# A change to a kernel

A Trainium2 kernel in raw Bass for eight cores. Each change is traced through the code before it is run; then its result is given, and at the end why.

## The inputs

From the reference program:

~~~python
kernel_name = 'mk_recurrent_d1_jaxref_1024_a8fac0'
~~~

The reference program's inputs, by name, type and shape, before any split over the cores:

~~~text
L0_attn_hidden_states: float32 [16, 2048, 1024]
L0_attn_x0_mu: float32 [1024]
L0_attn_x0_w: float32 [160, 1024]
L0_attn_x2_w: float32 [1024, 160]
L0_attn_x_bias: float32 [5, 1024]
L0_attn_r_w: float32 [512, 1024]
L0_attn_w_w1: float32 [64, 1024]
L0_attn_w_w2: float32 [512, 64]
L0_attn_w_b2: float32 [512]
L0_attn_k_w: float32 [512, 1024]
L0_attn_v_w: float32 [1024, 1024]
L0_attn_g_w: float32 [1024, 1024]
L0_attn_bonus: float32 [4, 128]
L0_attn_gn_w: float32 [1024]
L0_attn_gn_b: float32 [1024]
L0_attn_o_w: float32 [1024, 1024]
L0_ffn_w_gate: int32 [3072, 1024]
L0_ffn_w_up: int32 [3072, 1024]
L0_ffn_w_down: int32 [1024, 3072]
~~~

## The kernel

This version passes the check below. Parts that the changes do not touch are left out, as marked.

~~~python
import numpy as np
import concourse.bass as bass
import concourse.mybir as mybir
from concourse.bass_utils import run_bass_kernel_spmd
F32 = mybir.dt.float32
BF16 = mybir.dt.bfloat16
I32 = mybir.dt.int32
U8 = mybir.dt.uint8
AF = mybir.ActivationFunctionType
ALU = mybir.AluOpType
AX = mybir.AxisListType
B, L, D = 16, 2048, 1024
NCORES = 8
SPC = B // NCORES
T = 512
NMT = L // T
NST = T // 128
NC = D // 128
KD, VD, NH, DK, DV, CH = 512, 1024, 4, 128, 256, 32
GLR, LR, HHID = 64, 32, 3072
NHC = HHID // 128
EPS = 1e-5
INV127 = 1.0 / 127.0
NCH = T // CH
W33 = NCH * 33
def host_consts():
    t = np.arange(128)
    sel = np.tile((t[:, None] < t[None, :]).astype(np.uint8), (1, NH))
    sm = np.ones((128, NCH, 33), np.float32)
    sm[:, :, 0] = 0.0
    return {"c_ident": np.eye(128, dtype=np.float32), "c_sel": sel,
            "c_smask": sm.reshape(128, W33)}
IR, IW, IK, IV, IG = 0, 1, 2, 3, 4
X0_ORDER = [IW, IR, IK, IV, IG, IW, IW, IW]
def host_weights(inp):
    d = {}
    def lhsT_tiles(w):
        o, i = w.shape
        return np.ascontiguousarray(w.T.reshape(i // 128, 128, o).transpose(1, 0, 2))
    def halves(w):
        return np.stack([lhsT_tiles(w[0:512]), lhsT_tiles(w[512:1024])])
# ... lines 42 to 69 left out
    wd = np.asarray(inp["L0_ffn_w_down"])
    gu = np.stack([wg.reshape(NHC, 128, NC, 128).transpose(0, 3, 2, 1),
                   wu.reshape(NHC, 128, NC, 128).transpose(0, 3, 2, 1)], axis=2)
    d["w_gu"] = np.ascontiguousarray(gu)
    d["w_fd"] = np.ascontiguousarray(
        wd.T.reshape(NHC, 128, 2, 512).transpose(2, 1, 0, 3))
    return d
WSHAPES = {
# ... lines 78 to 83 left out
    "w_gnw": ([128, D], F32), "w_gnb": ([128, D], F32),
    "w_x0mu": ([128, NC], F32),
    "w_gu": ([NHC, 128, 2, NC, 128], I32), "w_fd": ([2, 128, NHC, 512], I32),
    "c_ident": ([128, 128], F32), "c_sel": ([128, NH * 128], U8),
    "c_smask": ([128, W33], F32),
}
N_MT = SPC * NMT
LAST = N_MT - 1
NGU = 4
RING = ["r", "k", "v0", "v1", "g0", "g1", "o0", "o1"]
LAST_CAST_GU = [3 if h < NGU else 2 + (h + h // 4) % 4 for h in range(NHC)]
LAST_CAST_RING = [3, 3, 3, 3, 4, 4, 1, 1]
LAST_CAST_WD = [[0, 0, 0, 0], [0, 0, 0, 0]]
LAST_CAST = 5
MIX_POS = {IW: 0, IR: 1, IK: 2, IV: 3, IG: 4}
XIN_SLOT = {IW: 0, IR: 1, IK: 0, IV: 1, IG: 0}
def tally(uses):
    casts = plain = kept = 0
    for i, last in uses:
        if i <= last:
            casts += 1
            kept += i == last
        else:
            plain += 1
    return casts, plain, kept
def gu_counts(it, hc):
    return tally([(i, LAST_CAST_GU[h]) for i in range(it + 1)
                  for h in range(hc % NGU, NHC, NGU) if (i, h) <= (it, hc)])
def ring_counts(it, j):
    return tally([(i, LAST_CAST_RING[h]) for i in range(it + 1)
                  for h in range(j % 4, 8, 4) if (i, h) <= (it, j)])
def wd_counts(it, half, g):
    return tally([(i, LAST_CAST_WD[h][g]) for i in range(it + 1)
                  for h in range(2) if (i, h) <= (it, half)])
def build_program():
    nc = bass.Bass("TRN2", target_bir_lowering=False)
    x_d = nc.dram_tensor("x", [SPC, L, D], F32, kind="ExternalInput").ap()
    out_d = nc.dram_tensor("out", [SPC, L, D], F32, kind="ExternalOutput").ap()
    wdr = {n: nc.dram_tensor(n, shp, dt, kind="ExternalInput").ap()
           for n, (shp, dt) in WSHAPES.items()}
    kept_gu = nc.dram_tensor("kept_gu", [NHC, 128, 2, NC, 128], BF16).ap()
    kept_ring = nc.dram_tensor("kept_ring", [8, 128, NC, 512], BF16).ap()
    kept_wd = nc.dram_tensor("kept_wd", [2, 4, 128, 6, 512], BF16).ap()
    ring_src = [wdr["w_r"], wdr["w_k"], wdr["w_v"][0], wdr["w_v"][1],
                wdr["w_g"][0], wdr["w_g"][1], wdr["w_o"][0], wdr["w_o"][1]]
    A = nc.alloc_sbuf_tensor
    sb_ring = A("sb_ring", [128, 4, NC, 512], BF16)
    sb_wx0 = A("sb_wx0", [128, NC, 256], BF16)
    sb_ww1 = A("sb_ww1", [128, NC, GLR], BF16)
# ... lines 133 to 141 left out
    sb_smask = A("sb_smask", [128, W33], BF16)
    sb_wd = A("sb_wd", [128, NHC, 512], BF16)
    sb_gu = A("sb_gu", [128, NGU, 2, NC, 128], BF16)
    sb_hall = A("sb_hall", [128, NHC, T], BF16)
    sb_xnT = A("sb_xnT", [128, NC, T], BF16)
    sb_dT = A("sb_dT", [128, NC, T], BF16)
# ... lines 148 to 204 left out
    PB = [nc.alloc_psum_tensor("PB%d" % i, [128, 512], F32) for i in range(8)]
    GB = [PB[0], PB[2]]
    UB = [PB[1], PB[3]]
    PM = PB[4:8]
# ... lines 209 to 214 left out
    sems = {}
    def S(name):
        if name not in sems:
            sems[name] = nc.alloc_semaphore(name)
        return sems[name]
    (d_id, d_cst, d_x0w, d_x2w, d_w2c, d_gn) = (
        S("d_" + n) for n in ("id", "cst", "x0w", "x2w", "w2c", "gn"))
    d_x = [S("d_x0"), S("d_x1")]
    d_res = [S("d_res%d" % t) for t in range(NST)]
    d_out = [S("d_out%d" % t) for t in range(NST)]
    d_gu = [S("d_gu%d" % i) for i in range(NGU)]
    d_ring = [S("d_ring%d" % i) for i in range(4)]
    d_wd = [S("d_wd%d" % i) for i in range(4)]
    l_gu = [S("l_gu%d" % i) for i in range(NGU)]
    l_ring = [S("l_ring%d" % i) for i in range(4)]
    l_wd = [S("l_wd%d" % i) for i in range(4)]
    k_gu = [S("k_gu%d" % i) for i in range(NGU)]
    k_ring = [S("k_ring%d" % i) for i in range(4)]
    k_wd = [S("k_wd%d" % i) for i in range(4)]
    (a_stat, a_x5, a_silu, a_h1, a_q, a_k, a_we, a_exE, a_exI, a_exS, a_dd,
     a_v, a_g, a_D, a_ksT, a_ogT) = (S("a_" + n) for n in (
         "stat", "x5", "silu", "h1", "q", "k", "we", "exE", "exI", "exS", "dd",
         "v", "g", "D", "ksT", "ogT"))
    (v_init, v_xnt, v_xnT, v_xin0, v_mx, v_xin, v_h, v_qk, v_dg, v_scan, v_suf,
     v_fac, v_S, v_o, v_sel, v_bn, v_og, v_sg, v_out) = (
         S("v_" + n) for n in (
             "init", "xnt", "xnT", "xin0", "mx", "xin", "h", "qk", "dg", "scan",
             "suf", "fac", "S", "o", "sel", "bn", "og", "sg", "out"))
    (t_xn, t_gu, t_x0, t_mx, t_w1, t_r, t_k, t_w2, t_dg, t_v, t_g, t_mt, t_ks,
     t_ow, t_wd, t_D, t_og, t_O) = (S("t_" + n) for n in (
         "xn", "gu", "x0", "mx", "w1", "r", "k", "w2", "dg", "v", "g", "mt",
         "ks", "ow", "wd", "D", "og", "O"))
# ... lines 247 to 254 left out
        def _(e):
            for s_ in all_sems[0::5]:
                e.sem_clear(s_)
        @pre.gpsimd
        def _(e):
            for s_ in all_sems[1::5]:
                e.sem_clear(s_)
        @pre.scalar
        def _(e):
            for s_ in all_sems[2::5]:
                e.sem_clear(s_)
        @pre.vector
        def _(e):
            for s_ in all_sems[3::5]:
                e.sem_clear(s_)
        @pre.tensor
        def _(e):
            for s_ in all_sems[4::5]:
                e.sem_clear(s_)
    def tok(it, t):
        s, m = divmod(it, NMT)
        return s, slice(m * T + t * 128, m * T + (t + 1) * 128)
    def out_banks(it, t):
        return PB[2:4] if it == LAST and t == 2 else P_o
    def d_unit(u):
        return (u % 4, u // 4)
    def sync_program(e):
        def load_x(it, j):
            n = 4 * it + j
            s, ts = tok(it, j)
            if it == 0:
                e.dma_start(x_first[j], x_d[s, ts, :]).then_inc(
                    d_x[j] if j < 2 else d_xp[j - 2], 16)
                return
            if j < 2:
                e.wait_ge(t_v, 8 * it)
            else:
                e.wait_ge(v_xnt, n - 1)
            e.dma_start(x_ln[j % 2], x_d[s, ts, :]).then_inc(d_x[j % 2], 16)
        def load_res(it, t):
            s, ts = tok(it, t)
            if t < 2:
                e.wait_ge(t_g, 8 * (it + 1))
            else:
                e.wait_ge(t_D, 8 * it + 5)
            e.dma_start(res[t], x_d[s, ts, :]).then_inc(d_res[t], 16)
        def store_out(it, t):
            s, ts = tok(it, t)
            e.wait_ge(v_out, 4 * it + t + 1)
            if it == LAST and t == 3:
                e.dma_start(out_d[s, ts, 0:512], res[t][:, 0:512]
                            ).then_inc(d_out[t], 16)
                e.wait_ge(v_out, 4 * it + t + 2)
                e.dma_start(out_d[s, ts, 512:1024], res[t][:, 512:1024]
                            ).then_inc(d_out[t], 16)
                return
            e.dma_start(out_d[s, ts, :], res[t]).then_inc(d_out[t], 16)
        def replicate_x5(it, n):
            if n == IG:
                e.wait_ge(t_mx, 10 * it + 2 * MIX_POS[IR] + 2)
            else:
                e.wait_ge(a_x5, it + 1)
            for j in range(4):
                e.dma_start(x5_rep[n][32 * j:32 * j + 32, :], x5_src[n]
                            ).then_inc(d_rep[n], 16)
        def keep_gu(it, hc):
            if it != LAST_CAST_GU[hc]:
                return
            e.wait_ge(d_gu[hc % NGU], 16 * gu_counts(it, hc)[0])
            e.dma_start(kept_gu[hc], sb_gu[:, hc % NGU]
                        ).then_inc(k_gu[hc % NGU], 16)
        def keep_ring(it, j):
            if it != LAST_CAST_RING[j]:
                return
            e.wait_ge(d_ring[j % 4], 32 * ring_counts(it, j)[0])
            e.dma_start(kept_ring[j], sb_ring[:, j % 4]
                        ).then_inc(k_ring[j % 4], 16)
        def keep_wd(it, half, g):
            if it != LAST_CAST_WD[half][g]:
                return
            e.wait_ge(d_wd[g], 32 * wd_counts(it, half, g)[0])
            e.dma_start(kept_wd[half, g], sb_wd[:, 6 * g:6 * g + 6, :]
                        ).then_inc(k_wd[g], 16)
        for j in range(NST):
            load_x(0, j)
        e.dma_start(sb_x0mu[:], wdr["w_x0mu"]).then_inc(d_cst, 16)
        e.dma_start(sb_xb[:], wdr["w_xb"]).then_inc(d_cst, 16)
        e.dma_start(sb_sel[:], wdr["c_sel"]).then_inc(d_cst, 16)
        for it in range(N_MT):
            nxt = it + 1 < N_MT
            keep_gu(it, 4)
            keep_gu(it, 5)
            replicate_x5(it, IR)
            replicate_x5(it, IK)
            replicate_x5(it, IV)
# ... lines 350 to 360 left out
            for hc in range(17, 22):
                keep_gu(it, hc)
            if nxt:
                load_x(it + 1, 0)
                load_x(it + 1, 1)
            keep_ring(it, 5)
            keep_gu(it, 22)
            keep_gu(it, 23)
            load_res(it, 0)
            load_res(it, 1)
            if nxt:
                load_x(it + 1, 2)
            for g in range(4):
                keep_wd(it, 0, g)
            if nxt:
                load_x(it + 1, 3)
            keep_ring(it, 6)
            keep_ring(it, 7)
            if nxt:
                for hc in range(4):
                    keep_gu(it + 1, hc)
            load_res(it, 2)
            load_res(it, 3)
            store_out(it, 0)
            for g in range(4):
                keep_wd(it, 1, g)
            store_out(it, 1)
            if nxt:
                keep_ring(it + 1, 0)
                keep_ring(it + 1, 1)
            store_out(it, 2)
            store_out(it, 3)
        for t in range(NST):
            e.wait_ge(d_out[t], 16 * (N_MT + t // 3))
    def pool_program(e):
        def cast_gu(it, hc):
            if it > LAST_CAST_GU[hc]:
                return
            n = it * NHC + hc
            sl = hc % NGU
            if n >= NGU:
                e.wait_ge(t_gu, n - NGU + 1)
                kept = gu_counts(*divmod(n - NGU, NHC))[2]
                if kept:
                    e.wait_ge(k_gu[sl], 16 * kept)
            e.dma_start(sb_gu[:, sl], wdr["w_gu"][hc],
                        max_dma_last_dim=8192).then_inc(d_gu[sl], 16)
        def cast_ring(it, j, p):
            if it > LAST_CAST_RING[j]:
                return
            sl = j % 4
            if p:
                e.dma_start(sb_ring[:, sl, 4:8], ring_src[j][:, 4:8],
                            max_dma_last_dim=8192).then_inc(d_ring[sl], 16)
                return
            if j < 2 and it:
                e.wait_ge(t_g, 8 * it - 4 + 4 * j)
            elif j < 4 and it:
                e.wait_ge(t_O, 4 * it)
            elif j == 4:
                e.wait_ge(t_r, it + 1)
            elif j == 5:
                e.wait_ge(t_k, it + 1)
            elif j >= 6:
                e.wait_ge(t_v, 8 * it + 4 * (j - 5))
            kept = ring_counts(it, j)[2] - (it == LAST_CAST_RING[j])
            if kept:
                e.wait_ge(k_ring[sl], 16 * kept)
            e.dma_start(sb_ring[:, sl, 0:4], ring_src[j][:, 0:4],
                        max_dma_last_dim=8192).then_inc(d_ring[sl], 16)
        def cast_wd(it, half, g, p):
            if it > LAST_CAST_WD[half][g]:
                return
            c0 = 6 * g + 3 * p
            if p:
                e.dma_start(sb_wd[:, c0:c0 + 3, :],
                            wdr["w_fd"][half, :, c0:c0 + 3, :],
                            max_dma_last_dim=8192).then_inc(d_wd[g], 16)
                return
            k = 2 * it + half
            if k:
                if g < 3:
                    e.wait_ge(t_wd, 3 * (k - 1) + g + 1)
                else:
                    e.wait_ge(t_D, 4 * k)
            kept = wd_counts(it, half, g)[2] - (it == LAST_CAST_WD[half][g])
            if kept:
                e.wait_ge(k_wd[g], 16 * kept)
            e.dma_start(sb_wd[:, c0:c0 + 3, :],
                        wdr["w_fd"][half, :, c0:c0 + 3, :],
                        max_dma_last_dim=8192).then_inc(d_wd[g], 16)
        def ln_rstd(it, j):
            n = 4 * it + j
            st = sb_ls[:, j, :]
            lr = sb_lr[:, j, :]
            if it == 0 and j % 2 == 0:
                e.wait_ge(v_lbn, j // 2 + 1)
                e.tensor_scalar(out=lr[:, 3:4], in0=lr[:, 1:2], scalar1=EPS,
                                scalar2=None, op0=ALU.add).then_inc(p_var, 1)
                e.wait_ge(p_var, n + 1)
                e.tensor_tensor(out=lr[:, 4:5], in0=lr[:, 3:4],
                                in1=sb_mh[:, 0:1], op=ALU.pow).then_inc(p_ln, 1)
                return
            stats = n - 1 if it else j // 2 + 1
            e.wait_ge(a_stat, stats)
            if it:
                e.wait_ge(v_xnt, n - 3)
            e.tensor_scalar(out=lr[:, 0:1], in0=st[:, 0:1], scalar1=1.0 / D,
                            scalar2=None, op0=ALU.mult)
            e.tensor_scalar(out=lr[:, 1:2], in0=st[:, 1:2], scalar1=1.0 / D,
                            scalar2=EPS, op0=ALU.mult, op1=ALU.add
                            ).then_inc(p_mean, 1)
            e.wait_ge(p_mean, stats)
            e.tensor_tensor(out=lr[:, 2:3], in0=lr[:, 0:1], in1=lr[:, 0:1],
                            op=ALU.mult).then_inc(p_msq, 1)
            e.wait_ge(p_msq, stats)
            e.tensor_tensor(out=lr[:, 3:4], in0=lr[:, 1:2], in1=lr[:, 2:3],
                            op=ALU.subtract).then_inc(p_var, 1)
            e.wait_ge(p_var, n + 1)
            e.tensor_tensor(out=lr[:, 4:5], in0=lr[:, 3:4], in1=sb_mh[:, 0:1],
                            op=ALU.pow).then_inc(p_ln, 1)
        def gn_rstd(it, t):
            n = 4 * it + t
            e.wait_ge(v_bn, n + 1)
            if n:
                e.wait_ge(v_og, n)
            e.tensor_scalar(out=sb_ve[:], in0=sb_mv[:, :, 1], scalar1=EPS,
                            scalar2=None, op0=ALU.add).then_inc(p_ve, 1)
            e.wait_ge(p_ve, n + 1)
            e.tensor_tensor(out=sb_rs[:], in0=sb_ve[:], in1=sb_mh[:],
                            op=ALU.pow).then_inc(p_gn, 1)
        e.memset(sb_mh[:], -0.5).then_inc(p_init, 1)
        e.dma_start(sb_id[:], wdr["c_ident"]).then_inc(d_id, 16)
        ln_rstd(0, 0)
        cast_gu(0, 0)
        cast_gu(0, 1)
        ln_rstd(0, 1)
        e.dma_start(sb_wx0[:], wdr["w_x0"]).then_inc(d_x0w, 16)
        ln_rstd(0, 2)
        e.dma_start(sb_wx2[:], wdr["w_x2"]).then_inc(d_x2w, 16)
        cast_gu(0, 2)
        ln_rstd(0, 3)
        e.dma_start(sb_ww1[:], wdr["w_w1"]).then_inc(d_x2w, 16)
        cast_gu(0, 3)
        cast_ring(0, 0, 0)
        cast_ring(0, 0, 1)
        cast_gu(0, 4)
        cast_gu(0, 5)
        e.dma_start(sb_ww2[:], wdr["w_w2"]).then_inc(d_w2c, 16)
        e.dma_start(sb_u[:], wdr["w_u"]).then_inc(d_w2c, 16)
        e.dma_start(sb_smask[:], wdr["c_smask"]).then_inc(d_w2c, 16)
        cast_gu(0, 6)
        cast_gu(0, 7)
# ... lines 514 to 523 left out
        cast_gu(0, 14)
        cast_ring(0, 3, 0)
        cast_gu(0, 15)
        cast_ring(0, 3, 1)
        cast_gu(0, 16)
        cast_ring(0, 4, 0)
        cast_gu(0, 17)
        cast_gu(0, 18)
        cast_ring(0, 4, 1)
        e.dma_start(sb_gnw[:], wdr["w_gnw"]).then_inc(d_gn, 16)
        e.dma_start(sb_gnb[:], wdr["w_gnb"]).then_inc(d_gn, 16)
        cast_gu(0, 19)
        cast_wd(0, 0, 0, 0)
        cast_gu(0, 20)
        cast_ring(0, 5, 0)
        cast_gu(0, 21)
        cast_gu(0, 22)
        cast_ring(0, 5, 1)
        cast_gu(0, 23)
        cast_wd(0, 0, 0, 1)
        for g in range(1, 4):
            cast_wd(0, 0, g, 0)
            cast_wd(0, 0, g, 1)
        for it in range(N_MT):
            nxt = it + 1 < N_MT
            if it:
                for hc in range(4, 8):
                    cast_gu(it, hc)
                for j in range(2, 6):
                    for p in range(2):
                        cast_ring(it, j, p)
                        cast_gu(it, 4 * j + 2 * p)
                        cast_gu(it, 4 * j + 2 * p + 1)
            else:
                for j in (6, 7):
                    cast_ring(0, j, 0)
                    cast_ring(0, j, 1)
            if it == 1:
                for j in (6, 7):
                    cast_ring(1, j, 0)
                    cast_ring(1, j, 1)
            if nxt:
                ln_rstd(it + 1, 0)
                if it:
                    for hc in range(4):
                        cast_gu(it + 1, hc)
            for t in range(NST):
                if nxt and t < 3:
                    ln_rstd(it + 1, t + 1)
                gn_rstd(it, t)
                if t == 1:
                    for g in range(4):
                        cast_wd(it, 1, g, 0)
                        cast_wd(it, 1, g, 1)
                if t == 2 and it == 0:
                    for hc in range(4):
                        cast_gu(1, hc)
                if t == 2 and nxt:
                    for j in (0, 1):
                        cast_ring(it + 1, j, 0)
                        cast_ring(it + 1, j, 1)
    def scalar_program(e):
        def load_gu(it, hc):
            if it >= N_MT or it <= LAST_CAST_GU[hc]:
                return
            sl = hc % NGU
            kept = gu_counts(it, hc)[2]
            if it <= LAST_CAST + 1:
                e.wait_ge(k_gu[sl], 16 * kept)
            e.dma_start(sb_gu[:, sl], kept_gu[hc]).then_inc(l_gu[sl], 16)
        def load_ring(it, j):
            if it >= N_MT or it <= LAST_CAST_RING[j]:
                return
            sl = j % 4
            kept = ring_counts(it, j)[2]
            if it <= LAST_CAST + 1:
                e.wait_ge(k_ring[sl], 16 * kept)
            e.dma_start(sb_ring[:, sl], kept_ring[j]).then_inc(l_ring[sl], 16)
        def load_wd(it, half, g):
            if it >= N_MT or it <= LAST_CAST_WD[half][g]:
                return
            k = 2 * it + half
            if g < 3:
                e.wait_ge(t_wd, 3 * (k - 1) + g + 1)
            if it <= LAST_CAST + 1:
                e.wait_ge(k_wd[g], 16 * wd_counts(it, half, g)[2])
            e.dma_start(sb_wd[:, 6 * g:6 * g + 6, :], kept_wd[half, g]
                        ).then_inc(l_wd[g], 16)
        def ln_stat(it, j):
            n = 4 * it + j
            if it:
                src = x_ln[j % 2]
                e.wait_ge(d_x[j % 2], 16 * (n // 2))
                e.wait_ge(p_ln, n - 3)
                e.wait_ge(v_h, NHC * it)
            else:
                src = x_first[j]
                e.wait_ge(d_x[1] if j == 1 else d_xp[1], 16)
            e.drain()
            e.activation(out=junk, in_=src, func=AF.Copy,
                         bias=0.0, scale=1.0, accum_out=sb_ls[:, j, 0:1])
            e.drain()
            e.activation(out=junk, in_=src, func=AF.Square,
                         accum_out=sb_ls[:, j, 1:2]).then_inc(a_stat, 1)
        def silu_gu(it, hc):
            p = hc % 2
            n = it * NHC + hc
            e.wait_ge(t_gu, n + 1)
            if n >= 2:
                e.wait_ge(v_h, n - 1)
            e.activation(out=sb_scr[:, p, :], in_=GB[p][:], func=AF.Silu,
                         bias=0.0, scale=INV127).then_inc(a_silu, 1)
            load_gu(*divmod(n + NGU, NHC))
        def silu_down(it, u):
            t, half = d_unit(u)
            e.wait_ge(t_D, 8 * it + u + 1)
            if u == 0 and it:
                e.wait_ge(v_sg, 4 * it)
            e.activation(out=gff[:, t * D + half * 512:t * D + half * 512 + 512],
                         in_=PB[u % 2][:], func=AF.Silu, bias=0.0, scale=INV127
                         ).then_inc(a_D, 1)
        def copy_ksT(it, t):
            e.wait_ge(t_ks, 4 * it + t + 1)
            e.activation(out=sb_ksT[:].rearrange("p h t -> p (h t)"),
                         in_=P_tr[:, 0:512], func=AF.Copy, bias=0.0, scale=1.0
                         ).then_inc(a_ksT, 1)
        def copy_ogT(it, t):
            n = 4 * it + t
            e.wait_ge(t_og, n + 1)
            if n:
                e.wait_ge(t_O, n)
            e.activation(out=sb_ogT[:].rearrange("p c t -> p (c t)"), in_=P_og,
                         func=AF.Copy, bias=0.0, scale=1.0).then_inc(a_ogT, 1)
# ... lines 657 to 697 left out
        silu_gu(0, 1)
        for it in range(N_MT):
            nxt = it + 1 < N_MT
            e.wait_ge(t_x0, it + 1)
            e.activation(out=sb_x5[:, 0, :], in_=PM[2][:], func=AF.Tanh)
# ... lines 703 to 736 left out
            for half in range(2):
                for t in range(NST):
                    e.wait_ge(t_v, 8 * it + 4 * half + t + 1)
                    if half == 0 and t == 0 and it:
                        e.wait_ge(v_o, 4 * it)
                    e.activation(out=sb_v[:, t, half * 512:half * 512 + 512],
# ... lines 743 to 748 left out
            for hc in range(19, 24):
                silu_gu(it, hc)
                if hc in (20, 22):
                    load_ring(it, hc // 2 - 4)
            if nxt:
                ln_stat(it + 1, 0)
            for half in range(2):
                if half == 1:
                    copy_ksT(it, 0)
                for t in range(NST):
                    e.wait_ge(t_g, 8 * it + 4 * half + t + 1)
                    e.activation(out=sb_gate[:, t, half * 512:half * 512 + 512],
                                 in_=PM[t][:], func=AF.Silu).then_inc(a_g, 1)
                load_ring(it + 1, half)
            for t in range(NST):
                if nxt and t < 3:
                    ln_stat(it + 1, t + 1)
                if t >= 2:
# ... lines 767 to 784 left out
    def vector_program(e):
        def make_h(it, hc):
            p = hc % 2
            n = it * NHC + hc
            e.wait_ge(a_silu, n + 1)
            if hc == 0 and it:
                e.wait_ge(t_D, 8 * it)
            e.scalar_tensor_tensor(out=sb_hall[:, hc, :], in0=UB[p][:],
                                   scalar=INV127, in1=sb_scr[:, p, :],
                                   op0=ALU.mult, op1=ALU.mult).then_inc(v_h, 1)
        def ln_xnt(it, j):
            n = 4 * it + j
            e.wait_ge(p_ln, n + 1)
            if n >= 2:
                e.wait_ge(t_xn, n - 1)
            e.tensor_scalar(out=xnt[j % 2],
                            in0=x_ln[j % 2] if it else x_first[j],
                            scalar1=sb_lr[:, j, 0:1], op0=ALU.subtract,
                            scalar2=sb_lr[:, j, 4:5], op1=ALU.mult
                            ).then_inc(v_xnt, 1)
        def copy_xnT(it, j):
            n = 4 * it + j
            e.wait_ge(t_xn, n + 1)
            if j == 0 and it:
                e.wait_ge(t_gu, NHC * it)
            e.tensor_copy(out=sb_xnT[:, :, j * 128:(j + 1) * 128],
                          in_=P_tr.rearrange("p (c t) -> p c t", c=NC)
                          ).then_inc(v_xnT, 1)
# ... lines 813 to 835 left out
        def mix_half(it, n, half):
# ... lines 837 to 839 left out
            if half == 0:
                if n == IW:
                    if it:
                        e.wait_ge(t_g, 8 * it)
                        e.wait_ge(d_out[0], 16 * it)
                        e.wait_ge(d_out[1], 16 * it)
# ... lines 846 to 859 left out
        def mix_sum(it, n):
            p = XIN_SLOT[n]
            e.drain()
            e.tensor_tensor(out=sb_xin[:, p], in0=sb_xin[:, p], in1=sb_xnT[:],
                            op=ALU.add).then_inc(v_xin, 1)
        def bcast(g):
            return g.unsqueeze(2).broadcast_to([128, NH * NCH, CH])
        def chunks(x):
            return x[:].rearrange("p h (c j) -> p (h c) j", j=CH)
        def flat(x):
            return x[:].rearrange("p h t -> p (h t)")
        def qk_product(it):
            e.wait_ge(a_q, 4 * it + 4)
            e.wait_ge(a_k, 4 * it + 4)
            if it:
                e.wait_ge(t_mt, 4 * it)
            e.tensor_tensor(out=flat(sb_x64), in0=flat(sb_q), in1=flat(sb_k),
                            op=ALU.mult).then_inc(v_qk, 1)
        def clear_pads(it):
            e.memset(sb_wc[:, :, :, 0:1], 0.0)
        def copy_diag(it):
            e.wait_ge(t_dg, it + 1)
            e.tensor_copy(out=sb_diag[:], in_=PM[3][:, 0:16]).then_inc(v_dg, 1)
# ... lines 883 to 928 left out
            def half_blocks(x, half):
                return x[:].rearrange("p h (b f j) -> p (h b) f j", f=2, j=64
                                      )[:, :, half, :].rearrange(
                                          "p b (c j) -> p b c j", j=CH)
# ... lines 933 to 945 left out
        def select_scores(it, t):
            e.wait_ge(t_mt, 4 * it + t + 1)
            if it == 0 and t == 0:
                e.wait_ge(d_cst, 48)
            e.copy_predicated(out=sb_mt[:].rearrange("p h t -> p (h t)"),
                              mask=sb_sel[:], data=P_mt[:]).then_inc(v_sel, 1)
        def update_state(it, t):
            e.wait_ge(t_ow, 4 * it + t + 1)
            for h in range(NH):
                e.scalar_tensor_tensor(
                    out=sb_S[:, h, :], in0=sb_S[:, h, :],
                    scalar=sb_GS[:, 4 * h + t:4 * h + t + 1],
                    in1=P_w[h // 2][:, 256 * (h % 2):256 * (h % 2) + 256],
                    op0=ALU.mult, op1=ALU.add)
            e.drain()
            e.tensor_copy(out=sb_Sb[:].rearrange("p h v -> p (h v)"),
                          in_=sb_S[:].rearrange("p h v -> p (h v)")
                          ).then_inc(v_S, 1)
        def evac_o(it, t):
            for h in range(NH):
                i = e.scalar_tensor_tensor(
                    out=o_sb[:, 256 * h:256 * h + 256],
                    in0=sb_v[:, t, 256 * h:256 * h + 256],
                    scalar=sb_diag[:, 4 * t + h:4 * t + h + 1],
                    in1=P_o[h // 2][:, 256 * (h % 2):256 * (h % 2) + 256],
                    op0=ALU.mult, op1=ALU.add)
            i.then_inc(v_o, 1)
# ... lines 973 to 1038 left out
        def first_stat(j):
            e.wait_ge(d_x[j] if j < 2 else d_xp[j - 2], 16)
            e.bn_stats(out=sb_bs[:, 2 * (j % 2), :], in_=x_first[j][:, 0:512])
            e.bn_stats(out=sb_bs[:, 2 * (j % 2) + 1, :],
                       in_=x_first[j][:, 512:1024])
            e.drain()
            e.bn_aggr(out=sb_lr[:, j, 0:2],
                      in_=sb_bs[:, 2 * (j % 2):2 * (j % 2) + 2, :].rearrange(
                          "p a b -> p (a b)")).then_inc(v_lbn, 1)
# ... lines 1048 to 1054 left out
        make_h(0, 1)
        for it in range(N_MT):
            nxt = it + 1 < N_MT
            mix_half(it, IW, 0)
            make_h(it, 2)
# ... lines 1060 to 1096 left out
            make_h(it, 23)
            if nxt:
                ln_xnt(it + 1, 0)
            select_scores(it, 0)
            for t in range(NST):
                update_state(it, t)
                evac_o(it, t)
                if nxt:
                    copy_xnT(it + 1, t)
                if t < 3:
                    select_scores(it, t + 1)
                group_norm(it, t)
                if nxt and t < 3:
                    ln_xnt(it + 1, t + 1)
                if t >= 2:
                    output(it, t - 2)
            if nxt:
                shift_and_xin0(it + 1)
                make_h(it + 1, 0)
            output(it, 2)
            if nxt:
                make_h(it + 1, 1)
            output(it, 3)
    def tensor_program(e):
        def xn_transpose(it, j):
# ... lines 1122 to 1125 left out
            if it:
                e.wait_ge(a_ksT, 4 * (it - 1) + j + 1)
            elif j >= 2:
                e.wait_ge(v_xnT, n - 1)
            dst = P_tr if it else P_first[j % 2]
            for c in range(NC):
                i = e.transpose(dst[:, c * 128:(c + 1) * 128],
                                xnt[j % 2][:, c * 128:(c + 1) * 128], sb_id[:])
            i.then_inc(t_xn, 1)
        def gate_up(it, hc):
            p = hc % 2
            n = it * NHC + hc
            sl = n % NGU
            casts, plain, _ = gu_counts(it, hc)
            if it <= LAST_CAST_GU[hc]:
                e.wait_ge(d_gu[sl], 16 * casts)
            else:
                e.wait_ge(l_gu[sl], 16 * plain)
            if hc < 2:
                e.wait_ge(v_xnT, 4 * (it + 1))
                if it:
                    e.wait_ge(a_D, 8 * it - 1)
                    e.wait_ge(v_sel, 4 * it)
            else:
                e.wait_ge(v_h, n - 1)
            for c in range(NC):
                e.matmul(GB[p][:], sb_gu[:, sl, 0, c, :], sb_xnT[:, c, :],
                         start=(c == 0), stop=(c == NC - 1))
            if hc == 0 and it:
                e.wait_ge(a_D, 8 * it)
            for c in range(NC):
                i = e.matmul(UB[p][:], sb_gu[:, sl, 1, c, :], sb_xnT[:, c, :],
                             start=(c == 0), stop=(c == NC - 1))
            i.then_inc(t_gu, 1)
        def wait_ring(it, j):
            casts, plain, _ = ring_counts(it, j)
            if it <= LAST_CAST_RING[j]:
                e.wait_ge(d_ring[j % 4], 32 * casts)
            else:
                e.wait_ge(l_ring[j % 4], 16 * plain)
        def wait_wd(it, half, g):
            casts, plain, _ = wd_counts(it, half, g)
            if it <= LAST_CAST_WD[half][g]:
                e.wait_ge(d_wd[g], 32 * casts)
            else:
                e.wait_ge(l_wd[g], 16 * plain)
        def mix_round(it, n, half):
            if half:
                e.wait_ge(v_mx, 40 * it + 8 * MIX_POS[n] + 4)
            elif n != IW:
                e.wait_ge(d_rep[n], 64 * (it + 1))
            for j in range(4):
                if n == IW:
                    x5 = sb_x5[32 * j:32 * j + 32, min(j, 1), :]
                else:
                    x5 = x5_rep[n][32 * j:32 * j + 32, :]
                i = e.matmul(PM[j][:], sb_wx2[32 * j:32 * j + 32, n, half, :],
                             x5, start=True, stop=True,
                             tile_position=(32 * j, 0))
            i.then_inc(t_mx, 1)
        def wait_xin(it, n):
            e.wait_ge(v_xin, 5 * it + MIX_POS[n] + 1)
        def scores(it, t):
            if t == 0:
                e.wait_ge(v_fac, it + 1)
                e.wait_ge(v_h, NHC * (it + 1))
            else:
                e.wait_ge(v_sel, 4 * it + t)
            b = 128 * t
            for h in range(NH):
                o0 = 128 * h
                for c in range(4):
                    q0 = b + 32 * c
                    e.matmul(P_mt[32 * c:32 * c + 32, o0 + 32 * c:o0 + 32 * c + 32],
                             sb_ke[:, h, q0:q0 + 32], sb_q[:, h, q0:q0 + 32],
                             start=True, stop=True, tile_position=(0, 32 * c),
                             skip_group_check=True)
                for c in (0, 2):
                    q0 = b + 32 * c
                    e.matmul(P_mt[32 * c:32 * c + 32,
                                  o0 + 32 * c + 32:o0 + 32 * c + 64],
                             sb_k[:, h, q0:q0 + 32], sb_q[:, h, q0 + 32:q0 + 64],
                             start=True, stop=True, tile_position=(0, 32 * c),
                             skip_group_check=True)
                i = e.matmul(P_mt[0:64, o0 + 64:o0 + 128],
                             sb_x64[:, h, b:b + 64], sb_x64[:, h, b + 64:b + 128],
                             start=True, stop=True, tile_position=(0, 0),
                             skip_group_check=True)
            i.then_inc(t_mt, 1)
        def ks_transpose(it, t):
            if t == 0:
                e.wait_ge(v_h, NHC * (it + 1))
            elif it + 1 < N_MT:
                e.wait_ge(v_xnT, 4 * (it + 1) + t)
            else:
                e.wait_ge(a_ksT, 4 * it + t)
            for h in range(NH):
                i = e.transpose(P_tr[:, h * 128:(h + 1) * 128],
                                sb_ks[:, h, 128 * t:128 * t + 128], sb_id[:])
            i.then_inc(t_ks, 1)
        def out_and_kv(it, t):
# ... lines 1227 to 1233 left out
            for h in range(NH):
                po = P_o[h // 2][:, 256 * (h % 2):256 * (h % 2) + 256]
                vv = sb_v[:, t, h * 256:(h + 1) * 256]
                if t == 0:
                    e.wait_ge(a_g, 8 * it + 5 + h // 2)
                e.matmul(po, sb_mt[:, h, :], vv, start=True, stop=False,
                         skip_group_check=True)
                e.matmul(po, sb_qt[:, h, 128 * t:128 * t + 128], sb_Sb[:, h, :],
                         start=False, stop=True, skip_group_check=True)
            for h in range(NH):
                pw = P_w[h // 2][:, 256 * (h % 2):256 * (h % 2) + 256]
                if t == 0:
                    e.wait_ge(a_g, 8 * it + 7 + h // 2)
                i = e.matmul(pw, sb_ksT[:, h, :],
                             sb_v[:, t, h * 256:(h + 1) * 256],
                             start=True, stop=True, skip_group_check=True)
            i.then_inc(t_ow, 1)
        def down_first(it, u):
            t, half = d_unit(u)
            if u >= 2:
                e.wait_ge(a_D, 8 * it + u - 1)
            for hc in range(12):
                if hc % 6 == 0 and t == 0:
                    wait_wd(it, half, hc // 6)
                i = e.matmul(PB[u % 2][:], sb_hall[:, hc, 128 * t:128 * t + 128],
                             sb_wd[:, hc, :], start=(hc == 0), stop=False,
                             skip_group_check=True)
                if t == 3 and hc % 6 == 5:
                    i.then_inc(t_wd, 1)
        def down_second(it, u):
            t, half = d_unit(u)
            for hc in range(12, NHC):
                if hc % 6 == 0 and t == 0:
                    wait_wd(it, half, hc // 6)
                i = e.matmul(PB[u % 2][:], sb_hall[:, hc, 128 * t:128 * t + 128],
                             sb_wd[:, hc, :], start=False, stop=(hc == NHC - 1),
                             skip_group_check=True)
                if t == 3 and hc == 17:
                    i.then_inc(t_wd, 1)
            i.then_inc(t_D, 1)
        def og_transpose(it, t):
            s = min(t + 2, 3)
            e.wait_ge(v_og, 4 * it + t + 1)
            e.wait_ge(v_S, 4 * it + s + 1)
            if t == 3 or (it == LAST and t == 2):
                e.wait_ge(a_ogT, 4 * it + t)
            for c in range(NC):
                i = e.transpose(P_og[:, c * 128:(c + 1) * 128],
                                sb_gate[:, t, c * 128:(c + 1) * 128], sb_id[:])
            i.then_inc(t_og, 1)
        def out_proj(it, t):
            po = out_banks(it, t)
            e.wait_ge(a_ogT, 4 * it + t + 1)
            e.wait_ge(v_o, 4 * it + min(t + 2, 3) + 1)
            if it == LAST and t == 2:
                e.wait_ge(a_ksT, 4 * it + 4)
                e.wait_ge(v_sel, 4 * it + 4)
            elif it == LAST and t == 3:
                e.wait_ge(v_sg, 4 * it + 2)
            elif t >= 2:
                e.wait_ge(v_sg, 4 * it + t)
            for half in range(2):
                wait_ring(it, 6 + half)
                for c in range(NC):
                    i = e.matmul(po[half][:], sb_ogT[:, c, :],
                                 sb_ring[:, 2 + half, c, :], start=(c == 0),
                                 stop=(c == NC - 1), skip_group_check=True)
                if it == LAST and t == 3 and half == 0:
                    i.then_inc(t_O, 1)
            i.then_inc(t_O, 1)
# ... lines 1304 to 1307 left out
        for it in range(N_MT):
            nxt = it + 1 < N_MT
            e.wait_ge(v_xin0, it + 1)
            if it == 0:
                e.wait_ge(d_x0w, 16)
            else:
                e.wait_ge(a_ogT, 4 * it)
            for c in range(NC):
# ... lines 1316 to 1324 left out
            if it == 0:
                e.wait_ge(d_x2w, 32)
            else:
                e.wait_ge(v_sg, 4 * it)
            mix_round(it, IW, 0)
# ... lines 1330 to 1347 left out
            for kt in range(4):
                for c in range(NC):
                    i = e.matmul(PM[kt][:],
                                 sb_ring[:, 0, c, kt * 128:(kt + 1) * 128],
                                 sb_xin[:, 1, c, :], start=(c == 0),
                                 stop=(c == NC - 1))
# ... lines 1354 to 1363 left out
            for kt in range(4):
                for c in range(NC):
                    i = e.matmul(PM[kt][:],
                                 sb_ring[:, 1, c, kt * 128:(kt + 1) * 128],
                                 sb_xin[:, 0, c, :], start=(c == 0),
                                 stop=(c == NC - 1))
# ... lines 1370 to 1396 left out
            for half in range(2):
                wait_ring(it, 2 + half)
                for t in range(NST):
                    if half == 0:
                        e.wait_ge(a_we, 4 * it + t + 1)
                    else:
                        e.wait_ge(a_v, 8 * it + t + 1)
                    for c in range(NC):
                        i = e.matmul(PM[t][:],
                                     sb_xin[:, 1, c, 128 * t:128 * t + 128],
                                     sb_ring[:, 2 + half, c, :], start=(c == 0),
                                     stop=(c == NC - 1))
                    i.then_inc(t_v, 1)
# ... lines 1410 to 1418 left out
            for half in range(2):
# ... lines 1420 to 1423 left out
                for t in range(NST):
                    if half == 1:
                        e.wait_ge(a_g, 8 * it + t + 1)
                    for c in range(NC):
                        i = e.matmul(PM[t][:],
                                     sb_xin[:, 0, c, 128 * t:128 * t + 128],
                                     sb_ring[:, half, c, :], start=(c == 0),
                                     stop=(c == NC - 1))
                    i.then_inc(t_g, 1)
            for t in range(NST):
                out_and_kv(it, t)
                if nxt:
                    xn_transpose(it + 1, t)
                if t < 3:
                    scores(it, t + 1)
                if it == 0 and t == 2:
                    og_transpose(0, 0)
                    ks_transpose(0, 3)
                    out_proj(0, 0)
                    down_first(0, 4)
                    down_second(0, 4)
                    down_first(0, 5)
                    down_second(0, 5)
                    continue
                down_first(it, 2 * t)
                if t >= 2:
                    og_transpose(it, t - 2)
                down_second(it, 2 * t)
                if t < 3:
                    ks_transpose(it, t + 1)
                if t >= 2:
                    out_proj(it, t - 2)
                if t == 3 and not nxt:
                    og_transpose(it, 2)
                down_first(it, 2 * t + 1)
                if t == 3 and not nxt:
                    out_proj(it, 2)
                    og_transpose(it, 3)
                down_second(it, 2 * t + 1)
            if nxt:
                og_transpose(it, 2)
                gate_up(it + 1, 0)
# ... lines 1466 to 1476 left out
def kernel(**inputs):
# ... lines 1478 to 1482 left out
    for nm, (shp, dt) in WSHAPES.items():
        src = wts[nm] if nm in wts else cons[nm]
        base[nm] = np.ascontiguousarray(src)
    in_maps = []
# ... lines 1487 to 1494 left out
~~~

## The check

Each version is built for the chip and then run in the instruction-level simulator with its race detector on. The run must end, and the outputs must be finite and agree with the reference within bounds. A version can fail by a data race, a semaphore race, a deadlock, NaN or inf, wrong values, a read of memory that it has not written, or a refusal by the build. The simulator fills memory that was never written with NaN and refuses most reads of bytes that still belong to an earlier tile.

## Change 1, to the kernel above

~~~diff
--- before.py
+++ after.py
@@ -278,6 +278,12 @@
         return PB[2:4] if it == LAST and t == 2 else P_o
     def d_unit(u):
         return (u % 4, u // 4)
+    def wd_place(it, half, g):
+        if it or not half:
+            return sb_wd[:, 6 * g:6 * g + 6, :]
+        if g < 2:
+            return sb_ring[:, g, 0:6, :]
+        return sb_wd[:, 6 * g - 12:6 * g - 6, :]
     def sync_program(e):
         def load_x(it, j):
             n = 4 * it + j
@@ -333,7 +339,7 @@
             if it != LAST_CAST_WD[half][g]:
                 return
             e.wait_ge(d_wd[g], 32 * wd_counts(it, half, g)[0])
-            e.dma_start(kept_wd[half, g], sb_wd[:, 6 * g:6 * g + 6, :]
+            e.dma_start(kept_wd[half, g], wd_place(it, half, g)
                         ).then_inc(k_wd[g], 16)
         for j in range(NST):
             load_x(0, j)
@@ -374,6 +380,8 @@
                 keep_wd(it, 0, g)
             if nxt:
                 load_x(it + 1, 3)
+            keep_wd(it, 1, 0)
+            keep_wd(it, 1, 1)
             keep_ring(it, 6)
             keep_ring(it, 7)
             if nxt:
@@ -382,8 +390,8 @@
             load_res(it, 2)
             load_res(it, 3)
             store_out(it, 0)
-            for g in range(4):
-                keep_wd(it, 1, g)
+            keep_wd(it, 1, 2)
+            keep_wd(it, 1, 3)
             store_out(it, 1)
             if nxt:
                 keep_ring(it + 1, 0)
@@ -413,7 +421,10 @@
                 e.dma_start(sb_ring[:, sl, 4:8], ring_src[j][:, 4:8],
                             max_dma_last_dim=8192).then_inc(d_ring[sl], 16)
                 return
-            if j < 2 and it:
+            if j < 2 and it == 1:
+                e.wait_ge(t_wd, 4 + j)
+                e.wait_ge(k_wd[j], 32)
+            elif j < 2 and it:
                 e.wait_ge(t_g, 8 * it - 4 + 4 * j)
             elif j < 4 and it:
                 e.wait_ge(t_O, 4 * it)
@@ -428,26 +439,16 @@
                 e.wait_ge(k_ring[sl], 16 * kept)
             e.dma_start(sb_ring[:, sl, 0:4], ring_src[j][:, 0:4],
                         max_dma_last_dim=8192).then_inc(d_ring[sl], 16)
-        def cast_wd(it, half, g, p):
-            if it > LAST_CAST_WD[half][g]:
-                return
-            c0 = 6 * g + 3 * p
-            if p:
-                e.dma_start(sb_wd[:, c0:c0 + 3, :],
-                            wdr["w_fd"][half, :, c0:c0 + 3, :],
-                            max_dma_last_dim=8192).then_inc(d_wd[g], 16)
-                return
-            k = 2 * it + half
-            if k:
-                if g < 3:
-                    e.wait_ge(t_wd, 3 * (k - 1) + g + 1)
+        def cast_wd(half, g, p):
+            dst = wd_place(0, half, g)
+            if half and not p:
+                if g < 2:
+                    e.wait_ge(t_g, 4 + 4 * g)
                 else:
-                    e.wait_ge(t_D, 4 * k)
-            kept = wd_counts(it, half, g)[2] - (it == LAST_CAST_WD[half][g])
-            if kept:
-                e.wait_ge(k_wd[g], 16 * kept)
-            e.dma_start(sb_wd[:, c0:c0 + 3, :],
-                        wdr["w_fd"][half, :, c0:c0 + 3, :],
+                    e.wait_ge(t_wd, g - 1)
+                    e.wait_ge(k_wd[g - 2], 16)
+            e.dma_start(dst[:, 3 * p:3 * p + 3, :],
+                        wdr["w_fd"][half, :, 6 * g + 3 * p:6 * g + 3 * p + 3, :],
                         max_dma_last_dim=8192).then_inc(d_wd[g], 16)
         def ln_rstd(it, j):
             n = 4 * it + j
@@ -533,17 +534,17 @@
         e.dma_start(sb_gnw[:], wdr["w_gnw"]).then_inc(d_gn, 16)
         e.dma_start(sb_gnb[:], wdr["w_gnb"]).then_inc(d_gn, 16)
         cast_gu(0, 19)
-        cast_wd(0, 0, 0, 0)
+        cast_wd(0, 0, 0)
         cast_gu(0, 20)
         cast_ring(0, 5, 0)
         cast_gu(0, 21)
         cast_gu(0, 22)
         cast_ring(0, 5, 1)
         cast_gu(0, 23)
-        cast_wd(0, 0, 0, 1)
+        cast_wd(0, 0, 1)
         for g in range(1, 4):
-            cast_wd(0, 0, g, 0)
-            cast_wd(0, 0, g, 1)
+            cast_wd(0, g, 0)
+            cast_wd(0, g, 1)
         for it in range(N_MT):
             nxt = it + 1 < N_MT
             if it:
@@ -567,18 +568,22 @@
                 if it:
                     for hc in range(4):
                         cast_gu(it + 1, hc)
+                else:
+                    for g in range(2):
+                        cast_wd(1, g, 0)
+                        cast_wd(1, g, 1)
             for t in range(NST):
                 if nxt and t < 3:
                     ln_rstd(it + 1, t + 1)
                 gn_rstd(it, t)
-                if t == 1:
-                    for g in range(4):
-                        cast_wd(it, 1, g, 0)
-                        cast_wd(it, 1, g, 1)
+                if t == 1 and it == 0:
+                    for g in range(2, 4):
+                        cast_wd(1, g, 0)
+                        cast_wd(1, g, 1)
                 if t == 2 and it == 0:
                     for hc in range(4):
                         cast_gu(1, hc)
-                if t == 2 and nxt:
+                if t == (2 if it else 3) and nxt:
                     for j in (0, 1):
                         cast_ring(it + 1, j, 0)
                         cast_ring(it + 1, j, 1)
@@ -603,7 +608,10 @@
             if it >= N_MT or it <= LAST_CAST_WD[half][g]:
                 return
             k = 2 * it + half
-            if g < 3:
+            if k == 2 and g < 2:
+                e.wait_ge(t_D, 8)
+                e.wait_ge(k_wd[g + 2], 32)
+            elif g < 3:
                 e.wait_ge(t_wd, 3 * (k - 1) + g + 1)
             if it <= LAST_CAST + 1:
                 e.wait_ge(k_wd[g], 16 * wd_counts(it, half, g)[2])
@@ -1248,6 +1256,8 @@
                              sb_v[:, t, h * 256:(h + 1) * 256],
                              start=True, stop=True, skip_group_check=True)
             i.then_inc(t_ow, 1)
+        def wd_col(it, half, hc):
+            return wd_place(it, half, hc // 6)[:, hc % 6, :]
         def down_first(it, u):
             t, half = d_unit(u)
             if u >= 2:
@@ -1256,7 +1266,7 @@
                 if hc % 6 == 0 and t == 0:
                     wait_wd(it, half, hc // 6)
                 i = e.matmul(PB[u % 2][:], sb_hall[:, hc, 128 * t:128 * t + 128],
-                             sb_wd[:, hc, :], start=(hc == 0), stop=False,
+                             wd_col(it, half, hc), start=(hc == 0), stop=False,
                              skip_group_check=True)
                 if t == 3 and hc % 6 == 5:
                     i.then_inc(t_wd, 1)
@@ -1266,7 +1276,8 @@
                 if hc % 6 == 0 and t == 0:
                     wait_wd(it, half, hc // 6)
                 i = e.matmul(PB[u % 2][:], sb_hall[:, hc, 128 * t:128 * t + 128],
-                             sb_wd[:, hc, :], start=False, stop=(hc == NHC - 1),
+                             wd_col(it, half, hc), start=False,
+                             stop=(hc == NHC - 1),
                              skip_group_check=True)
                 if t == 3 and hc == 17:
                     i.then_inc(t_wd, 1)
@@ -1437,10 +1448,10 @@
                 if t < 3:
                     scores(it, t + 1)
                 if it == 0 and t == 2:
+                    down_first(0, 4)
                     og_transpose(0, 0)
                     ks_transpose(0, 3)
                     out_proj(0, 0)
-                    down_first(0, 4)
                     down_second(0, 4)
                     down_first(0, 5)
                     down_second(0, 5)
~~~

### Trace

1. Hunks in the diff's order.
- `wd_place`: at iteration 0, half 1, groups 0 and 1 live in `sb_ring[:, g, 0:6, :]` and groups 2 and 3 in `sb_wd` columns 0:6 and 6:12. Everything else stays at `6 * g`.
- `keep_wd`: its source becomes `wd_place`.
- SP: `keep_wd(it, 1, 0)` and `(it, 1, 1)` move up after `load_x(it + 1, 3)`; groups 2 and 3 stay after `store_out(it, 0)`.
- `cast_ring`: at it 1, j 0 and 1 wait on `t_wd` 4 + j and `k_wd[j]` 32.
- `cast_wd`: new signature; half 1 waits on `t_g` (g<2), or on `t_wd` and `k_wd[g - 2]`.
- Pool: the calls for half 1, groups 0 and 1, run after `ln_rstd(1, 0)`; groups 2 and 3 run at t 1; ring casts for iteration 1 run at t 3.
- `load_wd` at k 2, g<2: `t_D` 8 and `k_wd[g + 2]` 32.
- PE: `wd_col` in the matmuls; `down_first(0, 4)` goes ahead of `og_transpose(0, 0)`.

2. Shapes and bytes. Each place is [128, 6, 512] BF16; ring slots are [128, 8, 512], so 0:6 fits, and `dst[:, 3 * p:3 * p + 3, :]` gives 0:3 and 3:6. The kept DRAM block is [128, 6, 512]. `wd_col` yields [128, 512], legal as a moving operand. Every column read was cast under the same mapping. No new allocation is made.

3. Are ring slots 0 and 1 free when half 1 lands? They hold j 4 and 5, read by the `t_g` matmuls. `e.wait_ge(t_g, 4 + 4 * g)` gives 4 for slot 0 and 8 for slot 1, the end of each half. `LAST_CAST_RING[4]` and `LAST_CAST_RING[5]` are 4, so no `keep_ring` of j 4 or 5 reads those slots at it 0. Closed by that wait.

4. Are `sb_wd` 0:6 and 6:12 free for groups 2 and 3? At half 0, `t_wd` reaches 1 after hc 5 of u 3 and 2 after hc 11. The waits are `t_wd` 1 and 2, the last readers on PE. The other reader is `keep_wd(0, 0, 0/1)`, guarded by `k_wd[g - 2]` at 16. Whether 16 names that one DMA is taken up in step 8.

5. Ring casts at it 1. `t_wd` 4 is group 0 of half 1 at u 7, and 5 is group 1. `k_wd[j]` 32 is the total of its two keeps, so that wait is unambiguous. In `load_wd` for k 2, `t_D` 8 covers the final reads by half 1 of `sb_wd` 0:12, and `k_wd[2]`, `k_wd[3]` at 32 cover the keeps. Group 2 waits on `t_wd` 6, and group 3's old region is read by half 0 only. The `load_wd` call sites are left out.

6. Does the new Pool order deadlock? `cast_wd(1, 1, 0)` needs `t_g` 8, which PE reaches before any `down_first`. Its ring inputs were cast earlier, and the scalar gates need `ln_stat(1, 0)`, which needs `p_ln` 1. Pool then runs `ln_rstd(1, 1)` and `gn_rstd(0, 0)`. `cast_wd(1, 2, 0)` needs `t_wd` 1, produced by `down_first(0, 3)` at PE's t 1, before `down_first(0, 4)`. It also needs `k_wd[0]`, issued by SP after `t_g` 8. SP's `load_x(1, 3)` needs `v_xnt` 6, coming from `ln_xnt(1, 1)` after group_norm(0, 0), whose Pool partner precedes this. No cycle appears in the printed lines.

7. Which increments can meet `d_wd[0]` at 32? Half 0 issues two DMAs of 16 on `d_wd[0]` before the loop. Half 1 issues two more on the same semaphore. The readers of half 0 are SP's `e.wait_ge(d_wd[g], 32 * wd_counts(it, half, g)[0])`, at 32, and PE's `wait_wd(0, 0, 0)`, at 32. Before the change, the half 1 cast waited on `t_wd` 1 and `k_wd[0]` 16, both downstream of a `d_wd[0]` 32 wait, so the second pair could not be in flight yet.

The change replaces these with `t_g` 4. PE reaches `t_g` 4 inside the gate projection, while its first `wait_wd` stands in `down_first(0, 0)`, after all 8 gate units. SP's 32 wait stands after `load_res(0, 0)`, which itself needs `t_g` 8. Pool waits between, namely `t_v` for rings 6 and 7, `a_stat`, `v_xnt`, `p_mean`, `p_msq` and `p_var` for `ln_rstd(1, 0)`, test no `d_wd`. So all four DMAs of 16 can be in flight on `d_wd[0]` before anyone has waited for 32.

Does being on Pool's one queue order them? The Trainium skill's DMA page says two DMAs through one queue are not ordered, and warns that a shared semaphore can be filled by a later DMA's early engine increments; one semaphore per in-flight slot is asked for. So 32 can be met partly by half 1's increments, and PE or the keep could read `sb_wd` 0:6 before half 0's data lands. For group 1, `t_g` 8 likewise says nothing about `d_wd[1]`. This stays open as a fault.

8. `k_wd[0]` at 16. SP issues `keep_wd(0, 0, 0)`, and after `load_x(1, 3)` issues `keep_wd(0, 1, 0)` on the same semaphore. Its own wait is `d_wd[0]` 64, and those casts no longer wait for `k_wd[0]` 16. Pool's `e.wait_ge(k_wd[g - 2], 16)` comes later, at t 1. Nothing between waits for the first keep, so both can be outstanding and either can supply the count. This second ambiguity would let `sb_wd` 0:6 be overwritten under the first keep. Old code had k 16 ahead of the second cast, which made the keeps sequential.

9. For groups 2 and 3 on `d_wd`: `t_wd` 1 comes at u 3, after `down_second(0, 0)` waited for `d_wd[2]` and `d_wd[3]` at 32. That order holds. Their keeps: `keep_wd(0, 1, 2)` has no printed wait on `k_wd[2]` 16, but later `k_wd[2]` waits are at 32, the total. Closed.

10. `down_first(0, 4)` early: u 4 is t 0, half 1, `PB[0]`, with `a_D` 3 waited, which frees u 2's bank. The group stays open across transposes and `out_proj(0, 0)`. Those target `P_og`, `P_tr` and `P_o`; the bindings of these are left out, so bank overlap cannot be judged there. The unchanged later path also puts `og_transpose` and `out_proj` within or beside an open unit.

11. Weighing. Placement and freeing of memory hold, and no cycle was found. The faults are the waits at 32 on `d_wd[0]` and `d_wd[1]`, met first, and the wait at 16 on `k_wd[0]` and `k_wd[1]`. They follow from missing order rather than timing, so a detector would be expected to report them on every schedule unless it takes one queue's DMAs as ordered. The forecast is a semaphore race on `d_wd`.

Verdict before the run: it fails with a semaphore race (chance of passing: 17 in 100).

### Result

The version failed with a semaphore race.

~~~text
SemaphoreRace: SP (I-229) waits for semaphore $124 d_wd0 >= 32, which can be met by Pool (I-726) (incremented it to 32) and also by Pool (I-751) (incremented it to 64): on hardware the wait may pass after either.
~~~

## Trying a fix

Step 7 found it: SP (I-229) is the keep's wait for `d_wd0` at 32, which Pool's half 1 cast (I-751) can also fill. Step 8's second ambiguity, `k_wd[0]` and `k_wd[1]` at 16, remains behind it. A repair must put each first keep's completion before the half 1 casts, which orders both semaphores.

~~~diff
--- before.py
+++ after.py
@@ -445,4 +445,5 @@
                 if g < 2:
                     e.wait_ge(t_g, 4 + 4 * g)
+                    e.wait_ge(k_wd[g], 16)
                 else:
                     e.wait_ge(t_wd, g - 1)
~~~

The first keep follows SP's wait for `d_wd[g]` at 32, so the half 1 casts now follow both counted increments, which also clears PE's wait. The second keep needs 64, so it follows the first. No cycle appears: the first keeps need `v_xnt` 5, and `ln_rstd(1, 0)` precedes the casts. The main risk is a left-out `load_wd` call site, where `t_D` 8 might be waited for too early. Chance of passing: 84 in 100.

The patched version passed the check.

The run confirms the added `e.wait_ge(k_wd[g], 16)` and shows no deadlock at the left-out `load_wd` call sites; nothing ran on a chip. It cures both ambiguities. "A repair must put each first keep's completion" is too strong: waiting for `d_wd[g]` 32 there would order the casts, and SP could wait before its second keep. Group 0's `t_g` 4 start is given up, since its first keep follows `load_res(0, 0)`, which waits for `t_g` 8.

## Why change 1 failed

The rule: where a wait counts DMA increments, a later increment on the shared semaphore that the wait does not count is safe only if it is ordered after the wait, or after the increments that the wait counted. The Trainium skill's DMA page gives the reason: a later DMA's early engine increments can fill the count, so a chip is exposed too. Before the change, half 1's cast of group 0 waited for `t_wd` 1 and `k_wd[0]` 16, both behind waits for half 0's pair.

The trace in hindsight. Step 7 decided it. It named SP's keep, the wait in the message, beside PE's. Step 8's fault, a `k_wd[g]` count of 16 that two keeps could serve, is not named by the message, and no run showed it alone; the same added line orders those keeps.

Step 10 left bank overlap open and step 5 the `load_wd` call sites. The patched version keeps the early `down_first(0, 4)` and those sites, so its pass shows no fault there that the check reports.

To carry over. When a change lets a later DMA start earlier, for example by moving it to other memory, check that the waits it drops were not also keeping two uses of one completion semaphore apart. Count every DMA that can be outstanding on that semaphore at each wait.
